# A change to a kernel

A Trainium2 kernel in raw Bass. Each change is traced through the code before it is run; then its result is given, and at the end why.

## The inputs

The reference program's inputs, by name, type and shape:

~~~text
x: float32 [8, 128, 512]
ctx_4096: float32 [8, 128, 512]
L0_attn_Wqk_w: float32 [128, 512]
L0_attn_Wqk_b: float32 [128]
L0_attn_Wv_w: float32 [64, 512]
L0_attn_Wv_b: float32 [64]
L0_attn_Wo_w: float32 [512, 64]
L0_attn_Wo_b: float32 [512]
L0_ffn_W: float32 [512, 512]
L0_ffn_b: float32 [512]
L0_ffn_A: float32 [64, 512]
L0_ffn_B: float32 [512, 64]
L0_ffn_gate_w: float32 [4, 512]
L0_ffn_gate_b: float32 [4]
L1_attn_codes_attn: int32 [4, 512, 512]
L1_attn_scales_attn: float32 [4, 512, 8]
L1_attn_codes_gu: int32 [2, 1792, 512]
L1_attn_scales_gu: float32 [2, 1792, 8]
L1_attn_codes_down: int32 [512, 1792]
L1_attn_scales_down: float32 [512, 28]
L1_attn_lora_A_h: float32 [6, 16, 512]
L1_attn_lora_A_down: float32 [16, 1792]
L1_attn_lora_B_attn: float32 [4, 512, 16]
L1_attn_lora_B_gu: float32 [2, 1792, 16]
L1_attn_lora_B_down: float32 [512, 16]
L1_xattn_Wq: float32 [512, 512]
L1_xattn_bq: float32 [512]
L1_xattn_Wk: float32 [512, 512]
L1_xattn_bk: float32 [512]
L1_ffn_gate_t: int32 [1792, 512]
L1_ffn_up_t: int32 [1792, 512]
L1_ffn_down_t: int32 [512, 1792]
L1_ffn_gate_s: float32 [1792]
L1_ffn_up_s: float32 [1792]
L1_ffn_down_s: float32 [512]
~~~

## The kernel

This version passes the check below. Parts that the changes do not touch are left out, as marked.

~~~python
from contextlib import ExitStack
import numpy as np
import concourse.bass as bass
from concourse import mybir
F32 = mybir.dt.float32
F32R = mybir.dt.float32r
I32 = mybir.dt.int32
ALU = mybir.AluOpType
ACT = mybir.ActivationFunctionType
AX = mybir.AxisListType
P = 128
NT = 8
T = NT * P
D = 512
KD = D // P
# ... lines 16 to 23 stand in the diff
R1 = 16
RG = 2 * R1
O_ROW = 64
DT = -(-NF // 3)
DQ_ROWS = 2 * QR + R1
BLOCK = 64
NB = D // BLOCK
CH = 512
RING = 4
TG = T // 512
LN_EPS = 1e-5
NF4 = np.array([-1.0, -0.6961928009986877, -0.5250730514526367, -0.39491748809814453,
                -0.28444138169288635, -0.18477343022823334, -0.09105003625154495, 0.0,
                0.07958029955625534, 0.16093020141124725, 0.24611230194568634, 0.33791524171829224,
                0.44070982933044434, 0.5626170039176941, 0.7229568362236023, 1.0], np.float32)
def _lines():
    def near(v, n):
        out, up, down = [v], v, v
        for _ in range(n):
            up, down = np.nextafter(up, np.float32(np.inf)), np.nextafter(down, np.float32(-np.inf))
# ... lines 44 to 79 left out
def decoder_kernel(nc, i, out):
# ... lines 81 to 83 left out
    with ctx:
        def sb(name, shape, dt=F32):
            return ctx.enter_context(nc.sbuf_tensor(name, shape, dt))
        def sem(name):
            return ctx.enter_context(nc.semaphore(name))
# ... lines 89 to 96 left out
        wl = sb("wl", [P, 2, 2 * CH], F32R)
        b_gu = sb("b_gu", [3 * RG, 2, 2 * P])
        b_st = sb("b_st", [3 * RG, 2, 2 * P], F32R)
        ah = sb("ah", [P, KD, 3 * RG], F32R)
        al = sb("al", [P, KD, 3 * RG], F32R)
        th = sb("th", [3 * RG, T], F32R)
        ff_s = sb("ff_s", [P, 2, 2])
        arena = sb("arena", [P, NF * T])
        fold = sb("fold", [P, NF, D])
        rbuf = sb("rbuf", [P, 2, D])
        ident = sb("ident", [P, P])
        st = sb("st", [P, 2, 6])
        mv = sb("mv", [P, 2, 2])
        rstd = sb("rstd", [P, 2, 3])
        minus_half = sb("minus_half", [P, 1])
        small = sb("small", [P, 2, 32])
        gate_v = sb("gate_v", [P, 2, 16])
        lm = sb("lm", [P, 2, RMAX])
        lmT = sb("lmT", [P, 2, P])
# ... lines 116 to 122 stand in the diff
        k_b = sb("k_b", [P, KD])
        wb = sb("wb", [P, 2 * KD + 1])
        ones = sb("ones", [1, P])
        ds = sb("ds", [P, D])
        lora_r = ds[0:O_ROW + R1, :]
        kq_s = ds[:, :].rearrange("p (e t) -> p e t", e=KD)
        beta_s = b_gu[0:1, 0, 0:P]
        hT = arena[:, :].rearrange("p (f t) -> p f t", f=NF)
        def carve(memory, start, n):
            return memory[:, start:start + n], start + n
        at = 0
        wsum, at = carve(arena, at, KD * D)
        woT, at = carve(arena, at, KD * D)
# ... lines 136 to 152 stand in the diff
        KQ_F, BETA_F, CTX_F = KD, KD + 1, NF
        kqT, at = carve(arena, 0, KD * T)
        beta, at = carve(arena, at, T)
        assert at <= xT_at
        ctx1, at = carve(arena, xT_at + KD * T, NT * D)
        assert at <= NF * T
        kqT = kqT.rearrange("p (j t) -> p j t", j=KD)
        ctx1 = ctx1.rearrange("p (b c) -> p b c", b=NT)
# ... lines 161 to 181 stand in the diff
        bank = [ctx.enter_context(nc.psum_tensor(f"bank{n}", [P, 512], F32)) for n in range(2)]
        heads_ps = ctx.enter_context(nc.psum_tensor("bank2345", [P, 4, 512], F32))
        bank += [heads_ps[:, n, :] for n in range(4)]
        bank += [ctx.enter_context(nc.psum_tensor(f"bank{n}", [P, 512], F32)) for n in (6, 7)]
        def gate_bank(s, tg):
            return bank[4 * s + tg][:, :]
        def up_bank(s, tg):
            return bank[4 * s + TG + tg][:, :]
# ... lines 190 to 196 stand in the diff
        in_gu = [sem(f"in_gu{n}") for n in range(2)]
        in_ctx1, in_kq, in_wk, in_wq, in_ds = sem("in_xctx"), sem("in_kq"), sem("in_wk"), sem("in_wq"), sem("in_ds")
        in_tgu = [sem(f"in_tgu{n}") for n in range(2)]
        in_tdn = sem("in_tdn")
        consts = sem("consts")
        ident_ready = sem("ident_ready")
        dve_step = sem("dve_step")
        pool_step = sem("pool_step")
        lines_drawn, joined, scaled = sem("lines_drawn"), sem("joined"), sem("scaled")
        hi_ready, w_ready = sem("hi_ready"), sem("w_ready")
        b_hi, b_ready = sem("b_hi"), sem("b_ready")
        a_hi, a_ready, t_ps, t_hi, t_ready = sem("a_hi"), sem("a_ready"), sem("t_ps"), sem("t_hi"), sem("t_ready")
        fold_ready, fold_kept = sem("fold_ready"), sem("fold_kept")
        ln_stats, ln_rstd, ln_sum, ln_done = sem("ln_stats"), sem("ln_rstd"), sem("ln_sum"), sem("ln_done")
# ... lines 211 to 217 stand in the diff
        gate_ps, up_ps, sil_ready, h_ready = (sem(n) for n in ("gate_ps", "up_ps", "sil_ready", "h_ready"))
        dn_hi, dn_ready, hu_used, d_ps = sem("dn_hi"), sem("dn_ready"), sem("hu_used"), sem("d_ps")
        kw_ps, kw_ready, kq_ps, kq_ready, kq_out = (sem(n) for n in ("kw_ps", "kw_ready", "kq_ps", "kq_ready", "kq_out"))
        x_ps, x_max, x_exp, xpT_ps, xpT_ready, xo_ps = (sem(n) for n in ("x_ps", "x_max", "x_exp", "xpT_ps", "xpT_ready", "xo_ps"))
        t_cast, t_gate_ps, t_up_ps, t_sil, t_h = (sem(n) for n in ("t_cast", "t_gate_ps", "t_up_ps", "t_sil", "t_h"))
        t_dhi, t_dlo, t_used, t_d_ps = (sem(n) for n in ("t_dhi", "t_dlo", "t_used", "t_d_ps"))
        out_done = sem("out_done")
        pool_seen, sp_seen = sem("pool_seen"), sem("sp_seen")
        block = ctx.enter_context(nc.Block())
        def chunk_dmas(c):
            return 1 if c < C_O else 3
        def codes_landed(eng, c):
            eng.wait_ge(in_codes[c % RING], 16 * sum(chunk_dmas(n) for n in range(c % RING, c + 1, RING)))
        def gu_slot(s):
# ... lines 232 to 243 stand in the diff
                    sp.dma_start(q_b[:, :], i["q_b"]).then_inc(in_bias, 16)
                    sp.dma_start(k_b[:, :], i["k_b"]).then_inc(in_bias, 16)
                    for c in range(RING):
                        sp.dma_start(codes[:, c, :], i["c_qkv"][c]).then_inc(in_codes[c], 16)
            sp.dma_start(x[:, :, :], i["x"]).then_inc(in_xn, 16)
            sp.dma_start(wo0[0:65, :], i["wo0"]).then_inc(in_wo0, 16)
            sp.dma_start(aT_gu, i["aT_gu"]).then_inc(in_agu, 16)
# ... lines 251 to 253 left out
            sp.dma_start(agT, i["agT"]).then_inc(in_ffn0, 16)
# ... lines 255 to 275 left out
            for c in range(RING, PLAN_END[0] + RING):
                load_chunk(c)
                if c == PLAN_END[0]:
                    sp.wait_ge(qkv_ps, NT)
                    sp.dma_start(wq1, i["wq1"]).then_inc(in_wq, 16)
# ... lines 281 to 284 left out
            sp.wait_ge(o_ps, NT)
# ... lines 286 to 289 left out
            sp.dma_start(w0T, i["w0T"]).then_inc(in_ffn0, 16)
            sp.dma_start(bT0[0:RMAX + 1, :], i["bT0"]).then_inc(in_ffn0, 16)
# ... lines 292 to 342 left out
        @block.tensor
        def _(pe):
            def transpose_tile(b, src, dst, done=xt_ps):
                for k in range(KD):
                    last = pe.transpose(dst[:, k * P:(k + 1) * P], src[:, k * P:(k + 1) * P], ident[:, :])
                last.then_inc(done, 1)
# ... lines 349 to 415 stand in the diff
                if c == 0:
                    pe.wait_ge(p_ready, NT)
                    pe.wait_ge(in_wk, 16 * KD)
                    pe.wait_ge(in_wq, 16)
                for d in range(KD):
                    last = pe.matmul(bank[2 + c][:, :], wk1[d][:, c * P:(c + 1) * P], wq1[:, d, :], start=(d == 0), stop=(d == KD - 1))
                last.then_inc(kw_ps, 1)
            def key_biases():
                for n in range(2 * KD):
                    e = slice(n % KD * P, (n % KD + 1) * P)
                    for d in range(KD):
                        lhs, rhs = (wq1[:, d, e], k_b) if n < KD else (wk1[d][:, e], q_b)
                        pe.matmul(bank[0][:, n:n + 1], lhs, rhs[:, d:d + 1], start=(d == 0), stop=(d == KD - 1))
                for d in range(KD):
                    last = pe.matmul(bank[0][0:1, 2 * KD:2 * KD + 1], q_b[:, d:d + 1], k_b[:, d:d + 1], start=(d == 0), stop=(d == KD - 1))
                last.then_inc(kw_ps, 1)
            pe.wait_ge(ident_ready, 1)
            qkv(0)
            for t in range(NT + 2):
# ... lines 435 to 459 stand in the diff
            def sims(b):
                pe.wait_ge(xt_ready, b + 1)
                pe.wait_ge(in_ctx[b % 2], 32 * (b // 2 + 1))
                if b >= 2:
                    pe.wait_ge(sim_exp, b - 1)
                for k in range(KD):
                    last = pe.matmul(bank[2 + b % 2][:, 0:P], xT[:, k, b * P:(b + 1) * P], ctxT_r[:, b % 2, k, :],
                                     start=(k == 0), stop=(k == KD - 1))
                last.then_inc(sim_ps, 1)
# ... lines 469 to 473 left out
            def keys(b):
# ... lines 475 to 480 left out
                for c in range(KD):
                    last = pe.matmul(bank[7][0:1, 0:P], wb[:, KD + c:KD + c + 1], ctxT_r[:, b % 2, c, :], start=(c == 0), stop=(c == KD - 1))
                last.then_inc(kq_ps, 1)
# ... lines 484 to 493 left out
            def ranks(b):
                pe.wait_ge(xt_ready, NT + b + 1)
# ... lines 496 to 500 left out
                for k in range(KD):
                    last = pe.matmul(bank[b % 2][:, 0:RMAX + NR], xT[:, k, b * P:(b + 1) * P], agT[:, k, :],
                                     start=(k == 0), stop=(k == KD - 1))
                last.then_inc(ag_ps, 1)
# ... lines 505 to 508 left out
            def lora_T(b):
# ... lines 510 to 512 left out
                pe.transpose(bank[7][0:RMAX, 0:P], lm[:, b % 2, :], ident[:, :]).then_inc(lm_ps, 1)
            def lora_out(b):
                pe.wait_ge(lmT_ready, b + 1)
                pe.matmul(bank[2 + b % 2][:, :], lmT[0:RMAX + 1, b % 2, :], bT0[0:RMAX + 1, :], start=False, stop=True).then_inc(f0_ps, 1)
            def attention_lora(n):
# ... lines 518 to 523 left out
                rows = slice(0, 3 * R1) if n < KD else slice(O_ROW, O_ROW + R1)
                pe.matmul(bank[4 + n % 2][:, :], lora_l[rows, j * P:(j + 1) * P], lora_r[rows, :], start=True, stop=True).then_inc(af_ps, 1)
# ... lines 526 to 537 left out
            for c in range(KD):
                for j in range(KD):
                    last = pe.matmul(bank[2 + c][:, :], wsum[:, j, c * P:(c + 1) * P], woT[:, j, :], start=(j == 0), stop=(j == KD - 1))
                last.then_inc(m_ps, 1)
            pe.wait_ge(m_ready, KD)
            def down_lora(j):
                if j >= 2:
                    pe.wait_ge(fold_kept, j - 1)
                rows = slice(QR * (j // DT), QR * (j // DT) + R1)
                pe.matmul(bank[4 + j % 2][:, :], a_d[rows, (j % DT) * P:(j % DT + 1) * P], bT_d[rows, :],
                          start=True, stop=True).then_inc(fold_ready, 1)
            for t in range(NT + 1):
                if t < NT:
                    pe.wait_ge(xt_ready, 2 * NT + t + 1)
                    if t >= 2:
                        pe.wait_ge(x1_ready, t - 1)
                    for k in range(KD):
                        last = pe.matmul(bank[t % 2][:, :], xT[:, k, t * P:(t + 1) * P], mT[:, k, :], start=(k == 0), stop=(k == KD - 1))
                    last.then_inc(x1_ps, 1)
                if t >= 1:
                    pe.wait_ge(x1_ready, t)
                    pe.wait_ge(xt_ready, 3 * NT)
# ... lines 560 to 566 left out
            for tg in range(TG):
                for k in range(KD):
                    for a, xs in ((ah, xh), (ah, xl), (al, xh)):
                        last = pe.matmul(bank[2 + tg][0:3 * RG, :], a[:, k, :], xs[:, k, tg * 512:(tg + 1) * 512],
# ... lines 571 to 590 left out
            def down_tile(half, s, w_sem, w_n, parts, first, last_one, done):
                pe.wait_ge(w_sem, w_n)
                for b in range(half * NT // 2, (half + 1) * NT // 2):
                    for p, (h, wp) in enumerate(parts):
                        last = pe.matmul(bank[b][:, :], h[:, s, b * P:(b + 1) * P], wp[:, s, 0:D],
                                         start=first and p == 0, stop=last_one and p == len(parts) - 1)
                last.then_inc(done, 1)
# ... lines 598 to 626 left out
            def x_probT(b):
# ... lines 628 to 632 left out
                pe.transpose(bank[4][:, 0:P], prob[:, b % 2, :], ident[:, :]).then_inc(xpT_ps, 1)
# ... lines 634 to 656 left out
            def t_gu_tile(s, j):
                pe.wait_ge(t_cast, j + 3)
                for tg in range(TG):
                    cols = slice(tg * 512, (tg + 1) * 512)
                    pe.wait_ge(t_h, 2 * j + tg + 1)
                    for g, dst, done in ((0, gate_bank(s, tg), t_gate_ps), (1, up_bank(s, tg), t_up_ps)):
                        for k in range(KD):
                            c = (2 * k + g) * P
                            pe.matmul(dst, wh[:, s, c:c + P], xh[:, k, cols], start=(k == 0), stop=False)
                            last = pe.matmul(dst, wh[:, s, c:c + P], xl[:, k, cols], start=False, stop=(k == KD - 1))
                        last.then_inc(done, 1)
# ... lines 668 to 675 left out
        def _(act):
            def lines(c, slot):
                for line_n, freed in DRAWN:
# ... lines 679 to 681 left out
                    nc.scalar.activation(line[:, line_n, :], codes[:, slot, :], ACT.Copy, bias=b, scale=a).then_inc(lines_drawn, 1)
# ... lines 683 to 688 left out
            def x_T_out(m, n=6, dst=xT, there=xt_ps, done=xt_ready):
                act.wait_ge(there, m + 1)
                b = m % NT
                nc.scalar.activation(dst[:, :, b * P:(b + 1) * P], bank[n][:, :].rearrange("p (k t) -> p k t", k=KD),
                                     ACT.Copy).then_inc(done, 1)
            def norm_tail(m):
                act.wait_ge(ln_rstd, m + 1)
                nc.scalar.activation(x[:, m % NT, :], rbuf[:, m % 2, :], ACT.Identity, bias=rstd[:, m % 2, 2:3],
                                     scale=rstd[:, m % 2, 1:2]).then_inc(ln_done, 1)
# ... lines 698 to 720 stand in the diff
                    early_lines(c + 1)
                if t == NT:
                    for c, after in enumerate(plan(1, 0)):
                        key_weights_out(c)
                        early_lines(after + 1)
                        if c == 0:
# ... lines 727 to 729 left out
                    nc.scalar.activation(wb[:, 0:2 * KD], bank[0][:, 0:2 * KD], ACT.Copy)
                    nc.scalar.activation(wb[0:1, 2 * KD:2 * KD + 1], bank[0][0:1, 2 * KD:2 * KD + 1], ACT.Copy).then_inc(kw_ready, 1)
                if t == 0:
                    act.wait_ge(in_agu, 16)
                    nc.scalar.activation(ah[:, :, :], aT_gu, ACT.Copy).then_inc(a_hi, 1)
            for t in range(NT + 2):
                if t < NT:
                    act.wait_ge(sim_max, t + 1)
                    nc.scalar.activation(prob[:, t % 2, :], bank[2 + t % 2][:, 0:P], ACT.Exp, bias=small[:, t % 2, 0:1],
                                         scale=float(P) ** -0.5, accum_out=small[:, t % 2, 1:2]).then_inc(sim_exp, 1)
# ... lines 740 to 745 left out
                if t < NT:
# ... lines 747 to 751 left out
                    nc.scalar.activation(beta_s, bank[7][0:1, 0:P], ACT.Identity, bias=wb[0:1, 2 * KD:2 * KD + 1]).then_inc(kq_ready, 1)
            for t in range(NT + 2):
                if 1 <= t <= NT:
# ... lines 755 to 757 left out
                    nc.scalar.activation(lmT[0:RMAX, (t - 1) % 2, :], bank[7][0:RMAX, 0:P], ACT.Copy).then_inc(lmT_ready, 1)
# ... lines 759 to 764 left out
            def gu_hi(s, chunk, half):
                act.wait_ge(scaled, chunk + 1)
                nc.scalar.activation(wh[:, s, half * CH:(half + 1) * CH], wst[:, :], ACT.Copy).then_inc(hi_ready, 1)
            def gu_lora_hi(s):
                nc.scalar.activation(b_st[:, s, :], b_gu[:, s, :], ACT.Copy).then_inc(b_hi, 1)
# ... lines 770 to 773 left out
            for c in range(KD):
                act.wait_ge(m_ps, c + 1)
                nc.scalar.activation(mT[:, c, :], bank[2 + c][:, :], ACT.Copy, scale=1.0 / 3.0).then_inc(m_ready, 1)
# ... lines 777 to 785 left out
            for tg in range(TG):
                act.wait_ge(t_ps, tg + 1)
                nc.scalar.activation(th[:, tg * 512:(tg + 1) * 512], bank[2 + tg][0:3 * RG, :], ACT.Copy).then_inc(t_hi, 1)
# ... lines 789 to 808 left out
            def hidden_hi(half, s, j, done):
                cols = slice(half * 512, (half + 1) * 512)
                nc.scalar.activation(xh[:, s, cols], hT[:, bass.ds(j, 1), cols].rearrange("p o t -> p (o t)"), ACT.Copy).then_inc(done, 1)
# ... lines 812 to 823 left out
            def dn_hi_parts(half, s, j):
                hidden_hi(half, s, j, dn_hi)
                nc.scalar.activation(wh[:, s, 0:D], fold[:, bass.ds(j, 1), :].rearrange("p o c -> p (o c)"), ACT.Copy).then_inc(dn_hi, 1)
# ... lines 827 to 829 left out
            for t in range(NT + 3):
# ... lines 831 to 839 left out
                if t < NT:
# ... lines 841 to 843 left out
                    nc.scalar.activation(prob[:, t % 2, :], bank[2 + t % 2][:, 0:P], ACT.Exp, bias=x_small(t, 0),
                                         scale=float(D) ** -0.5, accum_out=x_small(t, 1)).then_inc(x_exp, 1)
# ... lines 846 to 850 left out
            def t_silu(s, j):
                for tg in range(TG):
                    act.wait_ge(t_gate_ps, 2 * j + tg + 1)
                    nc.scalar.activation(hT[:, bass.ds(j, 1), tg * 512:(tg + 1) * 512].rearrange("p o t -> p (o t)"),
                                         gate_bank(s, tg), ACT.Silu, scale=ff_s[:, s, 0:1]).then_inc(t_sil, 1)
# ... lines 856 to 872 left out
        def _(pool):
            steps = [0]
            def link(ins):
                steps[0] += 1
                ins.then_inc(pool_step, 1)
                pool.wait_ge(pool_step, steps[0])
# ... lines 879 to 882 left out
            def rstd_of(m):
                pool.wait_ge(ln_stats, m + 1)
                link(nc.gpsimd.tensor_scalar(rstd[:, m % 2, 0:1], mv[:, m % 2, 1:2], LN_EPS, None, ALU.add))
                last = nc.gpsimd.tensor_tensor(rstd[:, m % 2, 1:2], rstd[:, m % 2, 0:1], minus_half[:, :], ALU.pow)
                if m < 3 * NT:
                    link(last)
                    last = nc.gpsimd.tensor_scalar(rstd[:, m % 2, 2:3], mv[:, m % 2, 0:1], rstd[:, m % 2, 1:2], -1.0, ALU.mult, ALU.mult)
                last.then_inc(ln_rstd, 1)
# ... lines 891 to 893 left out
        def _(dve):
            steps = [0]
            def link(ins):
                steps[0] += 1
                ins.then_inc(dve_step, 1)
                dve.wait_ge(dve_step, steps[0])
            def f32(m):
                return m.bitcast(F32)
            def join(c, before_last=None):
# ... lines 903 to 924 left out
                nc.vector.scalar_tensor_tensor(wst[:, :], L(7), 0.0, L(3), ALU.max, ALU.add).then_inc(joined, 1)
                dve.wait_ge(joined, base + 7)
            def attention_chunk(c):
                join(c)
                if c >= C_O:
                    nc.vector.tensor_tensor(woT[:, c - C_O, :], wst[:, :], scales[:, c % RING, :], ALU.mult).then_inc(scaled, 1)
# ... lines 931 to 933 left out
                nc.vector.tensor_tensor(put.rearrange("p (b c) -> p b c", b=NB), wst[:, :].rearrange("p (b c) -> p b c", b=NB),
                                        s_qkv[:, c * NB:(c + 1) * NB].unsqueeze(2).to_broadcast([P, NB, BLOCK]), ALU.mult).then_inc(scaled, 1)
# ... lines 936 to 938 left out
            def down_chunk(c):
                join(c)
                nc.vector.tensor_tensor(fold[:, c - C_DN, :], wst[:, :], scales[:, c % RING, :], ALU.mult).then_inc(scaled, 1)
# ... lines 942 to 946 left out
            def ln_head(m, add):
# ... lines 948 to 950 left out
                add(rbuf[:, s, :], x[:, b, :])
                dve.wait_ge(ln_sum, m + 1)
                link(nc.vector.bn_stats(st[:, s, :], rbuf[:, s, :]))
                nc.vector.bn_aggr(mv[:, s, :], st[:, s, :]).then_inc(ln_stats, 1)
            def plus(n):
                return lambda r, xb: nc.vector.tensor_tensor(r, xb, bank[n][:, :], ALU.add).then_inc(ln_sum, 1)
            def x_low(m, n=6):
                dve.wait_ge(xt_ready, m + 1)
# ... lines 959 to 1019 stand in the diff
                    dve.wait_ge(o_ps, t)
# ... lines 1021 to 1028 stand in the diff
                    dve.wait_ge(a_hi, 1)
                    nc.vector.tensor_tensor(al[:, :, :], aT_gu, f32(ah[:, :, :]), ALU.subtract).then_inc(a_ready, 1)
            for t in range(NT + 1):
                if t < NT:
                    s = t % 2
                    dve.wait_ge(sim_ps, t + 1)
                    link(nc.vector.tensor_reduce(small[:, s, 2:3], bank[2 + s][:, 0:P], AX.X, ALU.max))
                    nc.vector.tensor_scalar(small[:, s, 0:1], small[:, s, 2:3], -float(P) ** -0.5, None, ALU.mult).then_inc(sim_max, 1)
# ... lines 1037 to 1039 left out
                if t < NT:
                    dve.wait_ge(sim_exp, t + 1)
                    link(nc.vector.reciprocal(small[:, s, 3:4], small[:, s, 1:2]))
                    nc.vector.tensor_scalar(prob[:, s, :], prob[:, s, :], small[:, s, 3:4], None, ALU.mult).then_inc(sim_p, 1)
                for c in plan(2, t):
                    chunk(c)
            def choose(b):
# ... lines 1047 to 1061 left out
                for n in range(1, NR):
                    last = nc.vector.tensor_scalar(lm[:, s, RANKS[n - 1]:RANKS[n]], ps[:, RANKS[n - 1]:RANKS[n]],
                                                   g[:, 7 + n:8 + n], None, ALU.mult)
                last.then_inc(lm_ready, 1)
            def add_lora(n):
# ... lines 1067 to 1070 left out
                nc.vector.tensor_tensor(dst, dst, bank[4 + n % 2][:, :], ALU.add).then_inc(af_added, 1)
# ... lines 1072 to 1083 left out
            def gu_chunk(c, slot, before_last):
                join(c, before_last)
                nc.vector.tensor_tensor(wst[:, :], wst[:, :], scales[:, slot, :], ALU.mult).then_inc(scaled, 1)
# ... lines 1087 to 1110 left out
            for b in range(NT + 1):
                if b < NT:
# ... lines 1113 to 1117 left out
                    nc.vector.tensor_tensor(rbuf[:, s, :], x[:, b, :], bank[s][:, :], ALU.add).then_inc(x1_ready, 1)
# ... lines 1119 to 1126 left out
                if b < NT:
                    dve.wait_ge(x1_ready, b + 1)
                    nc.vector.tensor_tensor(x[:, b, :], x[:, b, :], rbuf[:, s, :], ALU.add).then_inc(x1_sum, 1)
                for j in range(2 * b, min(2 * b + 2, NF)):
                    dve.wait_ge(fold_ready, j + 1)
                    nc.vector.tensor_tensor(fold[:, j, :], fold[:, j, :], bank[4 + j % 2][:, :], ALU.add).then_inc(fold_kept, 1)
# ... lines 1133 to 1157 left out
            def x2_sum(b):
                nc.vector.tensor_tensor(x[:, b, :], x[:, b, :], bank[b][:, :], ALU.add).then_inc(ln_sum, 1)
# ... lines 1160 to 1165 left out
            def norm_of(m):
                b, s = m % NT, m % 2
                dve.wait_ge(ln_rstd, m + 1)
                nc.vector.tensor_scalar(x[:, b, :], x[:, b, :], mv[:, s, 0:1], rstd[:, s, 1:2],
                                        ALU.subtract, ALU.mult).then_inc(ln_done, 1)
# ... lines 1171 to 1174 left out
            def dn_low_parts(half, s, j):
# ... lines 1176 to 1178 left out
                nc.vector.tensor_tensor(wl[:, s, 0:D], fold[:, bass.ds(j, 1), :].rearrange("p o c -> p (o c)"),
                                        f32(wh[:, s, 0:D]), ALU.subtract).then_inc(dn_ready, 1)
# ... lines 1181 to 1200 left out
            def x_max_of(b):
# ... lines 1202 to 1204 left out
                nc.vector.tensor_scalar(x_small(b, 0), x_small(b, 2), -float(D) ** -0.5, None, ALU.mult).then_inc(x_max, 1)
# ... lines 1206 to 1214 left out
            for t in range(2, NT + 3):
                if t < NT:
                    x_max_of(t)
                if t - 2 < NT:
# ... lines 1219 to 1222 left out
                    nc.vector.scalar_tensor_tensor(x[:, b, :], bank[5 + s][:, :], x_small(b, 3), x[:, b, :],
                                                   ALU.mult, ALU.add).then_inc(ln_sum, 1)
# ... lines 1225 to 1229 left out
            with dve.Fori(0, NF // 2) as n:
                for s in range(2):
                    j = 2 * n + s
                    for tg in range(TG):
# ... lines 1234 to 1236 left out
                        nc.vector.scalar_tensor_tensor(h, up_bank(s, tg), ff_s[:, s, 1:2], h, ALU.mult, ALU.mult).then_inc(t_h, 1)
# ... lines 1238 to 1240 left out
            def last_first(b):
# ... lines 1242 to 1244 left out
                link(nc.vector.tensor_tensor(rbuf[:, b % 2, :], bank[b][:, :], ds[:, :], ALU.mult))
                nc.vector.tensor_tensor(x[:, b, :], x[:, b, :], rbuf[:, b % 2, :], ALU.add).then_inc(ln_sum, 1)
# ... lines 1247 to 1251 left out
                last_first(b)
                if b > NT // 2:
                    last_norm(b - 1)
            last_norm(NT - 1)
def layout(a):
    c = np.ascontiguousarray
    f = {k: np.asarray(v) for k, v in a.items()}
# ... lines 1259 to 1270 stand in the diff
        return c(m.transpose(1, 4, 3, 0, 2).reshape(NF, P, KD * 2 * P))
    sgu = f["L1_attn_scales_gu"].reshape(2, NF, P, KD, 2)
    A, Ba, Bgu = f["L1_attn_lora_A_h"], f["L1_attn_lora_B_attn"], f["L1_attn_lora_B_gu"]
    lora_l, lora_r = np.zeros((O_ROW + R1, D), np.float32), np.zeros((O_ROW + R1, D), np.float32)
    lora_l[:3 * R1], lora_r[:3 * R1] = Ba[:3].transpose(0, 2, 1).reshape(3 * R1, D), A[:3].reshape(3 * R1, D)
    lora_l[O_ROW:], lora_r[O_ROW:] = A[3], Ba[3].T
    b_gu = np.zeros((NF, 3, 2, R1, 2, P), np.float32)
    for g in range(2):
        b_gu[:, :, g, :, g, :] = Bgu[g].reshape(NF, 1, P, R1).transpose(0, 1, 3, 2)
    b_gu = b_gu.reshape(NF, 3 * RG, 2 * P)
    a_d, bT_d = np.zeros((DQ_ROWS, DT * P), np.float32), np.zeros((DQ_ROWS, D), np.float32)
    for n in range(3):
        part = f["L1_attn_lora_A_down"][:, n * DT * P:(n + 1) * DT * P]
        a_d[n * QR:n * QR + R1, :part.shape[1]] = part
# ... lines 1285 to 1292 stand in the diff
        "c_qkv": c(ca[:3].reshape(3 * KD, P, D)), "c_o": c(ca[3].T.reshape(KD, P, D)),
        "s_qkv": c(sa[:3].reshape(3, KD, P, NB).transpose(2, 0, 1, 3).reshape(P, -1)),
        "s_o": c(sa[3].T.reshape(KD, 2, D)), "lora_l": lora_l, "lora_r": lora_r,
        "aT_gu": rows(np.tile(A[4:6].reshape(RG, D).T, 3)), "b_gu": b_gu, "a_d": a_d, "bT_d": bT_d,
        "c_gu": wide(f["L1_attn_codes_gu"][0], f["L1_attn_codes_gu"][1]),
        "s_gu": c(sgu.transpose(1, 4, 3, 0, 2).reshape(NF, 2, 2 * CH)),
        "c_dn": c(f["L1_attn_codes_down"].T.reshape(NF, P, D)), "s_dn": c(f["L1_attn_scales_down"].T.reshape(NF, 2, D)),
        "wk1": f["L1_xattn_Wk"].reshape(KD, P, D), "wq1": rows(f["L1_xattn_Wq"]),
        "q_b": c(f["L1_xattn_bq"].reshape(KD, P).T), "k_b": c(f["L1_xattn_bk"].reshape(KD, P).T),
        "t_gu": wide(f["L1_ffn_gate_t"], f["L1_ffn_up_t"]),
        "ts_gu": c(np.stack([f["L1_ffn_gate_s"], f["L1_ffn_up_s"]], 1).reshape(NF, P, 2)),
        "t_dn": rows(c(f["L1_ffn_down_t"].T)), "ds": f["L1_ffn_down_s"][None],
# ... lines 1305 to 1317 left out
~~~

## The check

Each version is built for the chip and then run in the instruction-level simulator with its race detector on. The run must end, and the outputs must be finite and agree with the reference within bounds. A version can fail by a data race, a semaphore race, a deadlock, NaN or inf, wrong values, a read of memory that it has not written, or a refusal by the build. The simulator fills memory that was never written with NaN and refuses most reads of bytes that still belong to an earlier tile.

## Change 1, to the kernel above

~~~diff
--- before.py
+++ after.py
@@ -16,8 +16,9 @@
 FF = 1792
 NF = FF // P
 HEADS, HD = 8, 8
-NQ = 4
-QR = P // NQ
+HA = HEADS * HD
+HR = HA + HEADS
+QR = 32
 RANKS = (8, 16, 32, 64)
 RMAX = RANKS[-1]
 NR = len(RANKS)
@@ -116,7 +117,10 @@
         probT = lmT
         prob = sb("prob", [P, 2, P])
         s_qkv = sb("s_qkv", [P, 3 * KD * NB])
-        qk_b = sb("qk_b", [P, 4])
+        qk_b = sb("qk_b", [HA, 2])
+        k_bm = sb("k_bm", [HA, HEADS])
+        head_m = sb("head_m", [HR, HEADS])
+        head_s = sb("head_s", [HR, HA])
         v_b = sb("v_b", [P, HEADS * HD])
         g_b = sb("g_b", [P, NR])
         q_b = sb("q_b", [P, KD])
@@ -136,17 +140,19 @@
         shared, at = carve(arena, at, KD * D)
         xT_at = at
         xT, at = carve(arena, at, KD * T)
-        wvT, at = carve(arena, at, KD * 64)
         wo0, at = carve(arena, at, D)
         agT, at = carve(arena, at, KD * (RMAX + NR))
         bT0, at = carve(arena, at, D)
         ctxT_r, at = carve(arena, at, 2 * D)
         bT_d, at = carve(arena, at, D)
         a_d, at = carve(arena, at, DT * P)
-        v1, at = carve(arena, at, 2 * HEADS * (HD + 1))
+        q_a, at = carve(arena, at, 2 * P)
+        rec, at = carve(arena, at, 2 * P)
         assert at <= NF * T
-        wsum, woT, shared, xT, wvT, agT = (m.rearrange("p (j c) -> p j c", j=KD) for m in (wsum, woT, shared, xT, wvT, agT))
-        wqkT = w0T = mT = wq1 = shared
+        qkvT = shared[:, 0:KD * 3 * HA].rearrange("p (j c) -> p j c", j=KD)
+        wsum, woT, shared, xT, agT = (m.rearrange("p (j c) -> p j c", j=KD) for m in (wsum, woT, shared, xT, agT))
+        w0T = mT = wq1 = shared
+        q_a, rec = (m.rearrange("p (s t) -> p s t", s=2) for m in (q_a, rec))
         wk1 = [m[:, 0:D] for m in (bT0, bT_d, a_d, ds)]
         ctxT_r = ctxT_r.rearrange("p (s j c) -> p s j c", s=2, j=KD)
         lora_l = wo0[0:O_ROW + R1, :]
@@ -161,21 +167,17 @@
         fold_flat = fold[:, :, :].rearrange("p f c -> p (f c)")
         t_dn = fold_flat.bitcast(I32).rearrange("p (f c) -> p f c", f=NF)
         at = 0
-        qk, at = carve(fold_flat, at, 2 * 4 * P)
-        q_aug, at = carve(fold_flat, at, 2 * P)
-        mz, at = carve(fold_flat, at, 2 * P)
+        attT, at = carve(fold_flat, at, 2 * P)
+        mz, at = carve(fold_flat, at, P)
+        kx, at = carve(fold_flat, at, 2 * HEADS * P)
         pT, at = carve(fold_flat, at, 2 * HEADS * P)
-        att, at = carve(fold_flat, at, 2 * 64)
-        attT, at = carve(fold_flat, at, 2 * P)
-        qk = qk.rearrange("p (s c t) -> p s c t", s=2, c=4)
-        q_aug = q_aug.rearrange("p (a t) -> p a t", a=2)
-        mz = mz.rearrange("p (a c) -> p a c", a=2)
-        pT = pT.rearrange("p (s j a t) -> p s j a t", s=2, j=NQ, a=2)
-        v1 = v1.rearrange("p (s h e) -> p s h e", s=2, h=HEADS)
-        att = att.rearrange("p (s c) -> p s c", s=2)
-        attT = attT.rearrange("p (s t) -> p s t", s=2)
+        vx, at = carve(fold_flat, at, 2 * HEADS * (HR + HD))
+        attT, kx, pT, vx = (attT.rearrange("p (s t) -> p s t", s=2), kx.rearrange("p (s h t) -> p s h t", s=2, h=HEADS),
+                            pT.rearrange("p (s h t) -> p s h t", s=2, h=HEADS), vx.rearrange("p (s c) -> p s c", s=2))
+        v_own = vx.rearrange("p s (h c) -> p s h c", h=HEADS)[:, :, :, 0:HD]
+        v_ones = vx[:, :, 0:HEADS * (HR + 1)].rearrange("p s (h c) -> p s h c", h=HEADS)[:, :, :, HA]
         KQ_F0, CTX_SLOT = NF - 6, NF - 2
-        assert at <= KQ_F0 * D
+        assert at <= CTX_SLOT * D
         kq_w = fold[:, KQ_F0:KQ_F0 + KD, :]
         ctx_r = fold[:, CTX_SLOT:NF, :]
         aT_gu = rbuf[:, 1, 0:KD * 3 * RG].rearrange("p (j c) -> p j c", j=KD)
@@ -190,7 +192,7 @@
         def x_small(b, n):
             return small[:, b % 2, 4 * (b // 2 % 2) + n:4 * (b // 2 % 2) + n + 1]
         in_x = [sem(f"in_x{n}") for n in range(4)]
-        in_qk, in_v, in_bias, in_xn, in_wo0 = sem("in_qk"), sem("in_v"), sem("in_bias"), sem("in_xn"), sem("in_wo0")
+        in_qk, in_bias, in_xn, in_wo0 = sem("in_qk"), sem("in_bias"), sem("in_xn"), sem("in_wo0")
         in_ffn0, in_lora, in_agu = sem("in_ffn0"), sem("in_lora"), sem("in_agu")
         in_ctx = [sem(f"in_ctx{n}") for n in range(2)]
         in_codes = [sem(f"in_codes{n}") for n in range(RING)]
@@ -211,7 +213,7 @@
         xt_ps, xt_ready, xl_ready, x2_ps, x2_ready = (sem(n) for n in ("xt_ps", "xt_ready", "xl_ready", "x2_ps", "x2_ready"))
         qkv_ps, qk_ready, v_ready = sem("qkv_ps"), sem("qk_ready"), sem("v_ready")
         s_ps, max_ready, max_ps, aug_ready, sT_ps, p_ready = (sem(n) for n in ("s_ps", "max_ready", "max_ps", "aug_ready", "sT_ps", "p_ready"))
-        pv_ps, att_ready, attT_ps, attT_ready, o_ps = (sem(n) for n in ("pv_ps", "att_ready", "attT_ps", "attT_ready", "o_ps"))
+        pv_ps, rec_ready, rb_ps, att_ready, o_ps = (sem(n) for n in ("pv_ps", "rec_ready", "rb_ps", "att_ready", "o_ps"))
         sim_ps, sim_max, sim_exp, sim_p, cx_ps = (sem(n) for n in ("sim_ps", "sim_max", "sim_exp", "sim_p", "cx_ps"))
         ag_ps, lm_ready, lm_ps, lmT_ready, f0_ps = (sem(n) for n in ("ag_ps", "lm_ready", "lm_ps", "lmT_ready", "f0_ps"))
         af_ps, af_added, m_ps, m_ready, x1_ps, x1_ready, x1_sum = (sem(n) for n in ("af_ps", "af_added", "m_ps", "m_ready", "x1_ps", "x1_ready", "x1_sum"))
@@ -232,12 +234,13 @@
             return (C_GU + 2 * s) % RING
         @block.sync
         def _(sp):
-            sp.dma_start(wqkT, i["wqkT"]).then_inc(in_qk, 16)
+            sp.dma_start(qkvT, i["qkvT"]).then_inc(in_qk, 16)
             for n in range(4):
                 sp.dma_start(xT[:, :, 2 * n * P:2 * (n + 1) * P], i["xT"][:, :, 2 * n * P:2 * (n + 1) * P]).then_inc(in_x[n], 16)
                 if n == 0:
-                    sp.dma_start(wvT, i["wvT"]).then_inc(in_v, 16)
                     sp.dma_start(qk_b[:, :], i["qk_b"]).then_inc(in_bias, 16)
+                    sp.dma_start(head_m[:, :], i["head_m"]).then_inc(in_bias, 16)
+                    sp.dma_start(head_s[:, :], i["head_s"]).then_inc(in_bias, 16)
                     sp.dma_start(v_b[:, :], i["v_b"].partition_broadcast(P)).then_inc(in_bias, 16)
                     sp.dma_start(g_b[:, :], i["g_b"].partition_broadcast(P)).then_inc(in_bias, 16)
                     sp.dma_start(s_qkv[:, :], i["s_qkv"]).then_inc(in_bias, 16)
@@ -349,67 +352,58 @@
             def qkv(b):
                 if b == 0:
                     pe.wait_ge(in_qk, 16)
-                    pe.wait_ge(in_v, 16)
                 if b % 2 == 0:
                     pe.wait_ge(in_x[b // 2], 16)
                 if b >= 1:
                     pe.wait_ge(qk_ready, b)
                     pe.wait_ge(v_ready, b)
-                if b >= 2:
-                    pe.wait_ge(att_ready, b - 1)
                 t = slice(b * P, (b + 1) * P)
-                for c in range(4):
+                for n in range(2):
                     for k in range(KD):
-                        pe.matmul(bank[0][:, c * P:(c + 1) * P], wqkT[:, k, c * P:(c + 1) * P], xT[:, k, t],
+                        pe.matmul(bank[0][0:HA, n * P:(n + 1) * P], qkvT[:, k, n * HA:(n + 1) * HA], xT[:, k, t],
                                   start=(k == 0), stop=(k == KD - 1))
                 for k in range(KD):
-                    last = pe.matmul(bank[1][:, 0:64], xT[:, k, t], wvT[:, k, :], start=(k == 0), stop=(k == KD - 1))
+                    last = pe.matmul(bank[0][:, 2 * P:2 * P + HA], xT[:, k, t], qkvT[:, k, 2 * HA:3 * HA], start=(k == 0), stop=(k == KD - 1))
                 last.then_inc(qkv_ps, 1)
             def scores(b):
                 pe.wait_ge(qk_ready, b + 1)
-                if b >= 1:
-                    pe.wait_ge(p_ready, b)
-                for a in range(2):
-                    for j in range(NQ):
-                        q = slice(QR * j, QR * (j + 1))
-                        last = pe.matmul(bank[2 + j][:, a * P:(a + 1) * P], qk[q, b % 2, a, :], qk[q, b % 2, 2 + a, :],
-                                         start=True, stop=True)
+                if b >= 2:
+                    pe.wait_ge(p_ready, b - 1)
+                for n in range(2):
+                    last = pe.matmul(bank[2 + 2 * (b % 2) + n][:, :], q_a[0:HA, b % 2, :],
+                                     kx[0:HA, b % 2, 4 * n:4 * n + 4, :].rearrange("p h t -> p (h t)"), start=True, stop=True)
                 last.then_inc(s_ps, 1)
             def max_rows(b):
                 pe.wait_ge(max_ready, b + 1)
                 if b >= 2:
                     pe.wait_ge(ln_sum, b - 1)
-                for a in range(2):
-                    last = pe.transpose(bank[7][:, a * P:(a + 1) * P], mz[:, a, :], ident[:, :])
-                last.then_inc(max_ps, 1)
+                pe.transpose(bank[7][0:HR, 0:P], mz[:, 0:HR], ident[:, :]).then_inc(max_ps, 1)
             def scores_T(b):
                 pe.wait_ge(aug_ready, b + 1)
-                for a in range(2):
-                    for j in range(NQ):
-                        q = slice(QR * j, QR * (j + 1))
-                        last = pe.matmul(bank[2 + j][:, a * P:(a + 1) * P], qk[q, b % 2, 2 + a, :], q_aug[q, a, :],
-                                         start=True, stop=True)
+                for h in range(HEADS):
+                    last = pe.matmul(bank[2 + 2 * (b % 2) + h // 4][:, h % 4 * P:(h % 4 + 1) * P], kx[0:HR, b % 2, h, :], q_a[0:HR, b % 2, :],
+                                     start=True, stop=True)
                 last.then_inc(sT_ps, 1)
             def heads_out(b):
                 pe.wait_ge(p_ready, b + 1)
-                pe.wait_ge(v_ready, min(b + 2, NT))
+                pe.wait_ge(v_ready, b + 1)
+                if b >= 1:
+                    pe.wait_ge(att_ready, b)
                 for h in range(HEADS):
-                    last = pe.matmul(bank[1][:, h * (HD + 1):(h + 1) * (HD + 1)], pT[:, b % 2, h % NQ, h // NQ, :],
-                                     v1[:, b % 2, h, :], start=True, stop=True)
+                    last = pe.matmul(bank[1][0:HR, 0:P], vx[:, b % 2, h * HR:(h + 1) * HR], pT[:, b % 2, h, :],
+                                     start=(h == 0), stop=(h == HEADS - 1))
                 last.then_inc(pv_ps, 1)
-            def heads_T(b):
+            def spread_sums(b):
+                pe.wait_ge(rec_ready, b + 1)
+                pe.matmul(bank[1][0:HA, P:2 * P], head_s[HA:HR, :], rec[HA:HR, b % 2, :], start=True, stop=True).then_inc(rb_ps, 1)
+            def o_proj(b):
                 pe.wait_ge(att_ready, b + 1)
-                if b >= 1:
-                    pe.wait_ge(xt_ready, b)
-                pe.transpose(bank[6][0:64, 0:P], att[:, b % 2, :], ident[:, :]).then_inc(attT_ps, 1)
-            def o_proj(b):
-                pe.wait_ge(attT_ready, b + 1)
                 if b == 0:
                     pe.wait_ge(in_wo0, 16)
-                pe.matmul(bank[7][:, :], attT[0:65, b % 2, :], wo0[0:65, :], start=True, stop=True).then_inc(o_ps, 1)
+                pe.matmul(bank[7][:, :], attT[0:HA + 1, b % 2, :], wo0[0:HA + 1, :], start=True, stop=True).then_inc(o_ps, 1)
             def x_T(layer, b):
                 pe.wait_ge(ln_done, layer * NT + b + 1)
-                if layer:
+                if layer or b:
                     pe.wait_ge(xt_ready, layer * NT + b)
                 transpose_tile(b, x[:, b, :], bank[6])
             def key_weights(c):
@@ -435,25 +429,22 @@
                 if t < NT:
                     scores(t)
                 if t >= 2:
-                    pe.wait_ge(attT_ready, t - 1)
                     x_T(0, t - 2)
+                if t + 1 < NT:
+                    qkv(t + 1)
+                if t < NT:
+                    max_rows(t)
+                if 1 <= t <= NT:
+                    spread_sums(t - 1)
                 if t == NT:
                     key_weights(0)
-                if t + 1 < NT:
-                    qkv(t + 1)
-                if t < NT:
-                    max_rows(t)
-                if 1 <= t <= NT:
-                    heads_T(t - 1)
-                if t == NT:
-                    key_weights(1)
                 if t < NT:
                     scores_T(t)
                 if 1 <= t <= NT:
                     o_proj(t - 1)
                 if t == NT:
-                    key_weights(2)
-                    key_weights(3)
+                    for c in range(1, KD):
+                        key_weights(c)
                     key_biases()
                 if t < NT:
                     heads_out(t)
@@ -698,23 +689,30 @@
             def key_weights_out(c):
                 act.wait_ge(kw_ps, c + 1)
                 nc.scalar.activation(kq_w[:, c, :], bank[2 + c][:, :], ACT.Copy).then_inc(kw_ready, 1)
+            def qk_out(b):
+                act.wait_ge(qkv_ps, b + 1)
+                if b == 0:
+                    act.wait_ge(consts, 1)
+                if b >= 2:
+                    act.wait_ge(sT_ps, b - 1)
+                nc.scalar.activation(q_a[0:HA, b % 2, :], bank[0][0:HA, 0:P], ACT.Identity, bias=qk_b[:, 0:1])
+                for h in range(HEADS):
+                    last = nc.scalar.activation(kx[0:HA, b % 2, h, :], bank[0][0:HA, P:2 * P], ACT.Identity,
+                                                bias=k_bm[:, h:h + 1], scale=head_m[0:HA, h:h + 1])
+                last.then_inc(qk_ready, 1)
+            qk_out(0)
             early_lines(0)
             for t in range(NT + 2):
                 if t >= 2:
                     x_T_out(t - 2)
-                if 1 <= t <= NT:
-                    act.wait_ge(attT_ps, t)
-                    if t == 1:
-                        act.wait_ge(consts, 1)
-                    if t >= 3:
-                        act.wait_ge(o_ps, t - 2)
-                    nc.scalar.activation(attT[0:64, (t - 1) % 2, :], bank[6][0:64, 0:P], ACT.Copy).then_inc(attT_ready, 1)
+                if t + 1 < NT:
+                    qk_out(t + 1)
                 if t < NT:
                     act.wait_ge(sT_ps, t + 1)
                     if t >= 2:
                         act.wait_ge(pv_ps, t - 1)
-                    nc.scalar.activation(pT[:, t % 2, :, :, :].rearrange("p j a t -> p j (a t)"), heads_ps[:, :, 0:2 * P],
-                                         ACT.Exp).then_inc(p_ready, 1)
+                    nc.scalar.activation(pT[:, t % 2, :, :].rearrange("p h t -> p (h t)"),
+                                         heads_ps[:, 2 * (t % 2):2 * (t % 2) + 2, :].rearrange("p n c -> p (n c)"), ACT.Exp).then_inc(p_ready, 1)
                     if t >= 1:
                         norm_tail(t - 1)
                 for c in plan(0, t):
@@ -959,61 +957,61 @@
                 cols = slice(m % NT * P, (m % NT + 1) * P)
                 nc.vector.tensor_tensor(xl[:, :, cols], bank[n][:, :].rearrange("p (k t) -> p k t", k=KD),
                                         f32(xh[:, :, cols]), ALU.subtract).then_inc(xl_ready, 1)
-            nc.vector.memset(attT[64:65, :, :], 1.0)
-            nc.vector.memset(lmT[64:65, :, :], 1.0)
-            nc.vector.memset(mz[:, :, :], 0.0)
+            nc.vector.memset(attT[HA:HA + 1, :, :], 1.0)
+            nc.vector.memset(lmT[RMAX:RMAX + 1, :, :], 1.0)
+            nc.vector.memset(mz[:, :], 0.0)
             nc.vector.memset(ones[:, :], 1.0)
-            nc.vector.memset(v1[:, :, :, HD:HD + 1], 1.0).then_inc(consts, 1)
+            link(nc.vector.memset(vx[:, :, :], 0.0))
+            nc.vector.memset(v_ones, 1.0)
+            dve.wait_ge(in_bias, 16 * 8)
+            nc.vector.tensor_scalar(k_bm[:, :], head_m[0:HA, :], qk_b[:, 1:2], None, ALU.mult).then_inc(consts, 1)
+            for n in range(2):
+                nc.vector.tensor_copy(kx[HA:HR, n, :, :], head_m[HA:HR, :].unsqueeze(2).to_broadcast([HEADS, HEADS, P]))
             nc.vector.sem_inc(h_ready, 4)
             nc.vector.sem_inc(up_ps, 2)
             nc.vector.sem_inc(b_ready, 2)
             nc.vector.sem_inc(t_h, 4)
             nc.vector.sem_inc(t_cast, 2)
-            dve.wait_ge(consts, 1)
-            def qkv_out(b):
+            def v_out(b):
                 dve.wait_ge(qkv_ps, b + 1)
                 if b >= 2:
-                    dve.wait_ge(sT_ps, b - 1)
                     dve.wait_ge(pv_ps, b - 1)
-                if b == 0:
-                    dve.wait_ge(in_bias, 16 * 6)
-                nc.vector.tensor_tensor(qk[:, b % 2, :, :], bank[0][:, :].rearrange("p (c t) -> p c t", c=4),
-                                        qk_b[:, :].unsqueeze(2).to_broadcast([P, 4, P]), ALU.add).then_inc(qk_ready, 1)
-                nc.vector.tensor_tensor(v1[:, b % 2, :, 0:HD], bank[1][:, 0:64].rearrange("p (h e) -> p h e", h=HEADS),
+                nc.vector.tensor_tensor(v_own[:, b % 2, :, :], bank[0][:, 2 * P:2 * P + HA].rearrange("p (h e) -> p h e", h=HEADS),
                                         v_b[:, :].rearrange("p (h e) -> p h e", h=HEADS), ALU.add).then_inc(v_ready, 1)
             def row_max(b):
                 dve.wait_ge(s_ps, b + 1)
                 s = b % 2
-                link(nc.vector.tensor_reduce(small[:, s, 0:8].rearrange("p (j a) -> p j a", j=NQ),
-                                             heads_ps[:, :, 0:2 * P].rearrange("p j (a k) -> p j a k", a=2), AX.X, ALU.max))
+                link(nc.vector.tensor_reduce(small[:, s, 0:HEADS].rearrange("p (n h) -> p n h", n=2),
+                                             heads_ps[:, 2 * s:2 * s + 2, :].rearrange("p n (h k) -> p n h k", h=4), AX.X, ALU.max))
                 if b >= 1:
                     dve.wait_ge(max_ps, b)
-                nc.vector.tensor_scalar(mz[:, :, :].rearrange("p a (j r) -> p a j r", j=NQ)[:, :, :, HD],
-                                        small[:, s, 0:8].rearrange("p (j a) -> p a j", j=NQ), -1.0, None, ALU.mult).then_inc(max_ready, 1)
+                nc.vector.tensor_scalar(mz[:, HA:HR], small[:, s, 0:HEADS], -1.0, None, ALU.mult).then_inc(max_ready, 1)
             def augment(b):
                 dve.wait_ge(max_ps, b + 1)
-                if b >= 1:
-                    dve.wait_ge(sT_ps, b)
-                nc.vector.tensor_tensor(q_aug, qk[:, b % 2, 0:2, :], bank[7][:, 0:2 * P].rearrange("p (a t) -> p a t", a=2),
-                                        ALU.add).then_inc(aug_ready, 1)
+                if b >= 2:
+                    dve.wait_ge(sT_ps, b - 1)
+                nc.vector.tensor_copy(q_a[HA:HR, b % 2, :], bank[7][HA:HR, 0:P]).then_inc(aug_ready, 1)
+            def invert_sums(b):
+                dve.wait_ge(pv_ps, b + 1)
+                nc.vector.reciprocal(rec[HA:HR, b % 2, :], bank[1][HA:HR, 0:P]).then_inc(rec_ready, 1)
+                if b >= 2:
+                    dve.wait_ge(o_ps, b - 1)
+                link(nc.vector.tensor_copy(attT[0:HA, b % 2, :], bank[1][0:HA, 0:P]))
             def normalise_heads(b):
-                dve.wait_ge(pv_ps, b + 1)
-                s = b % 2
-                o = bank[1][:, 0:HEADS * (HD + 1)].rearrange("p (h e) -> p h e", h=HEADS)
-                link(nc.vector.reciprocal(small[:, s, 8:16], o[:, :, HD]))
-                link(nc.vector.tensor_scalar(small[:, s, 16:24], small[:, s, 8:16], float(D // HEADS) ** -0.5, None, ALU.mult))
-                if b >= 2:
-                    dve.wait_ge(attT_ps, b - 1)
-                nc.vector.tensor_tensor(att[:, s, :].rearrange("p (h e) -> p h e", h=HEADS), o[:, :, 0:HD],
-                                        small[:, s, 16:24].unsqueeze(2).to_broadcast([P, HEADS, HD]), ALU.mult).then_inc(att_ready, 1)
-            qkv_out(0)
+                dve.wait_ge(rb_ps, b + 1)
+                nc.vector.tensor_tensor(attT[0:HA, b % 2, :], attT[0:HA, b % 2, :], bank[1][0:HA, P:2 * P], ALU.mult).then_inc(att_ready, 1)
+            v_out(0)
             for t in range(NT + 1):
+                if t >= 1:
+                    invert_sums(t - 1)
                 if t < NT:
                     row_max(t)
                 if t + 1 < NT:
-                    qkv_out(t + 1)
+                    v_out(t + 1)
                 if t < NT:
                     augment(t)
+                if t >= 1:
+                    normalise_heads(t - 1)
                 for c in plan(0, t)[:1] if t < NT else plan(1, 0)[:1]:
                     chunk(c)
                 if t >= 1:
@@ -1021,8 +1019,6 @@
                     if t == 1:
                         dve.wait_ge(in_xn, 16)
                     ln_head(t - 1, plus(7))
-                if t < NT:
-                    normalise_heads(t)
                 for c in plan(0, t)[1:] if t < NT else plan(1, 0)[1:]:
                     chunk(c)
                 if t == 0:
@@ -1259,12 +1255,12 @@
     def rows(m, n=P):
         return c(m.reshape(-1, n, m.shape[-1]).transpose(1, 0, 2))
     x2, ctx2 = f["x"].reshape(T, D), f["ctx_4096"].reshape(T, D)
-    wqk = f["L0_attn_Wqk_w"].reshape(2, NQ, HD, 2, D)
-    wqkT = np.zeros((D, 2, 2, NQ, QR), np.float32)
-    wqkT[..., :HD] = wqk.transpose(4, 3, 0, 1, 2)
-    qk_b = np.zeros((NQ, QR, 2, 2), np.float32)
-    qk_b[:, :HD] = f["L0_attn_Wqk_b"].reshape(2, NQ, HD, 2).transpose(1, 2, 3, 0)
-    qk_b[:, HD, 1, :] = 1.0
+    wqk = f["L0_attn_Wqk_w"].reshape(HA, 2, D)
+    qkv = np.concatenate([wqk[:, 0], wqk[:, 1], f["L0_attn_Wv_w"]])
+    heads = np.arange(HEADS)
+    head_m = np.concatenate([np.repeat(heads, HD), heads])[:, None] == heads
+    head_s = np.zeros((HR, HA), np.float32)
+    head_s[HA:] = (heads[:, None] == np.repeat(heads, HD)) * HA ** -0.5
     ca, sa = f["L1_attn_codes_attn"], f["L1_attn_scales_attn"]
     def wide(g, u):
         m = np.stack([g, u]).reshape(2, NF, P, KD, P)
@@ -1285,8 +1281,8 @@
         bT_d[n * QR:n * QR + R1] = f["L1_attn_lora_B_down"].T
     return {
         "x": rows(x2), "xT": rows(c(x2.T)), "ctx": rows(ctx2), "ctxT": rows(c(ctx2.T)),
-        "wqkT": rows(wqkT.reshape(D, 4 * P)), "qk_b": c(qk_b.reshape(P, 4)),
-        "wvT": rows(c(f["L0_attn_Wv_w"].T)), "v_b": f["L0_attn_Wv_b"][None],
+        "qkvT": rows(c(qkv.T)), "qk_b": f["L0_attn_Wqk_b"].reshape(HA, 2), "v_b": f["L0_attn_Wv_b"][None],
+        "head_m": head_m.astype(np.float32), "head_s": head_s,
         "wo0": np.concatenate([f["L0_attn_Wo_w"].T, f["L0_attn_Wo_b"][None]]),
         "w0T": rows(c(f["L0_ffn_W"].T)), "agT": rows(np.concatenate([f["L0_ffn_A"].T, f["L0_ffn_gate_w"].T], 1)),
         "bT0": np.concatenate([f["L0_ffn_B"].T, f["L0_ffn_b"][None]]), "g_b": f["L0_ffn_gate_b"][None],
~~~

### Trace

**Step 1. Hunks in order.**
- Constants: `HA`=64, `HR`=72, `QR`=32; `NQ` goes.
- SBUF: `qk_b` becomes [64,2]; `k_bm`, `head_m`, `head_s` are new.
- Arena: `wvT` and `v1` go; `q_a` and `rec` come; `qkvT` lies in `shared`.
- Fold: `attT`, `mz`, `kx`, `pT`, `vx`; the bound becomes `CTX_SLOT * D`.
- Semaphores: `in_v`, `attT_ps`, `attT_ready` go; `rec_ready`, `rb_ps` come.
- SP: one `qkvT` load and two more `in_bias` loads.
- PE: q, k, v all in bank 0; scores alternate banks 2,3 and 4,5; `heads_out` and `spread_sums` share bank 1.
- ACT: `qk_out`. DVE: `v_out`, `invert_sums`, a new `normalise_heads`. `layout`: new weights.

**Step 2. Space.** Arena words: 6144 + 4096 + 512 + 272 + 512 + 1024 + 512 + 640 + 256 + 256 = 14224, against `NF * T` = 14336. Fold: 256 + 128 + 2048 + 2048 + 1280 = 5760, against 12·512 = 6144. Both asserts hold. The named tensors grow by 312 bytes a partition; the full total cannot be formed from the printed lines.

**Step 3. Does the looser fold bound hurt?** `kq_w` is words 4096 to 6143, so it covers slot 1 of `pT` from head 5 and all of `vx`. Its writer `key_weights_out(0)` runs after `act.wait_ge(kw_ps, c + 1)`. That increment comes from `key_weights(0)` at t=8, behind `heads_out(7)` on PE. The Trainium skill's TensorE page says matmuls complete in program order, so the last readers are finished.

**Step 4. First writers.** The `in_bias` loads are qk_b, head_m, head_s, v_b, g_b, s_qkv, q_b, k_b: eight, matching `16 * 8`. ACT reads `head_m`, `qk_b` and `k_bm` after `consts`, which sits on the `k_bm` instruction, after that wait. `kx[HA:HR]` is written after `consts`, but its reader `scores_T` waits on `aug_ready`, a later DVE increment. `vx` is cleared under `link`, then gets `v_ones`; `heads_out` waits on `v_ready`. `rec` and `q_a` rows 64 to 71 are written before `rec_ready` and `aug_ready`. No NaN source appears.

**Step 5. Arithmetic.** In slot s, `v_own` for head h is at 80h; block h starts at 72h, so v falls on columns 8h to 8h+7. `v_ones` at 73h+64 falls on column 64+h. Accumulating eight heads gives rows 0 to 63 of outputs and rows 64 to 71 of sums. `kx` is head_m·k + head_m·bias, with a one in row 64+h for head h, meeting −max in `q_a` row 64+h. `head_s` carries 64^-0.5, equal to the old `float(D // HEADS) ** -0.5`. Values agree.

**Step 6. Operand legality.** Partition starts are 0 or 64. `head_s[HA:HR]` and `rec[HA:HR]` both start at 64. The widest matmul is 512 fp32 columns, one bank. `heads_out` opens with start at h=0 and no other start in bank 1 comes before h=7, so its accumulation bits survive.

**Step 7. Slot reuse.** `qk_out(2)` rewrites slot 0 after `sT_ps` 1, so both score passes of tile 0 have finished. `scores(2)` rewrites banks 2,3 after `p_ready` 1. `augment(2)` waits for `sT_ps` 1. `invert_sums(2)` waits for `o_ps` 1 before rewriting `attT` slot 0. `max_rows(2)` waits for `ln_sum` 1 before rewriting bank 7, and `o_proj(0)` follows `scores_T(1)`, whose `aug_ready` 2 covers the DVE read of bank 7. In this loop bank 6 now serves only `x_T`, with `xt_ready` for b≥1.

**Step 8. Can the queues block?**
- t=0: `qkv(0)`, `qk_out(0)`, `v_out(0)`, `scores(0)`, `qkv(1)`, `row_max(0)`, `max_rows(0)`, `augment(0)`, `scores_T(0)`; ACT passes `qk_out(1)` and reaches exp.
- t=1: DVE does `invert_sums(0)`, `row_max(1)`, `v_out(2)`, `augment(1)`, then waits for `rb_ps` 1; PE posts it after `max_rows(1)`.
- t=5: `x_T(0, 3)` needs `ln_done` 4 from ACT's trip 4, already issued.
- t=8: `x_T(0, 6)` needs `ln_done` 7 from ACT's trip 7; `spread_sums(7)` precedes `key_weights(0)`, so `normalise_heads(7)` is served.

No cycle is visible. The inner waits of `join` and `lines` are left out.

**Step 9. Bank 1, PE against DVE.** `reciprocal(...).then_inc(rec_ready, 1)` fires before `link(nc.vector.tensor_copy(attT[0:HA, b % 2, :], bank[1][0:HA, 0:P]))`. `spread_sums(b)` waits only for `rec_ready` and writes `bank[1][0:HA, P:2 * P]`: other columns, but the same bank and partitions 0 to 63. Can they overlap? For t=1 to 7, PE passes `max_rows(t)` first, whose `max_ready` t+1 comes from `row_max(t)`, which DVE issues after the linked copy. Those seven trips are ordered.

**Step 10. The last trip.** At t=8 there is no `max_rows` and no `row_max`. PE does `x_T(0, 6)`, waiting for `ln_done` 7 and `xt_ready` 6, neither of which depends on `invert_sums(7)`. Then `rec_ready` 8 releases `spread_sums(7)`. On DVE the copy of tile 7 waits only for `o_ps` 6, met in the previous trip. Nothing orders this PE write against that DVE read. The skill's PSUM page calls such a pair on one bank and quadrant a collision even at disjoint columns, with wrong data for the reader.

**Step 11. Bank 0, ACT against DVE.** Both `qk_out(b)` and `v_out(b)` start from `qkv_ps` b+1. ACT reads `bank[0][0:HA, 0:2 * P]` in nine instructions, and DVE reads `bank[0][:, 2 * P:2 * P + HA]`. For b=1, ACT at t=0 has passed `early_lines(0)` and DVE has passed `row_max(0)`; no wait links them. The same PSUM page counts read against read as a collision too. This recurs for most tiles. Before the change DVE alone read banks 0 and 1 here.

**Step 12. Weighing.** Space, values, initialisation, slots and progress all close. Two unordered same-bank pairs remain: bank 0 between ACT and DVE reads in most trips, and bank 1 between the matmul of `spread_sums(7)` and the DVE copy. Bytes are disjoint in both, so a detector that looks only at bytes would see neither; one that holds PSUM by bank should meet bank 0 first, or bank 1 at the last tile if it ignores paired reads. The forecast is a PSUM bank conflict, with considerable doubt about how strictly banks are checked.

Verdict before the run: it fails with a data race (chance of passing: 47 in 100).

### Result

The version failed with a data race.

~~~text
PsumBankConflict: PSUM bank conflict (core 0): Activation READ(bank0) and the earlier DVE READ(bank0) both use PSUM bank 0, partitions 0-31, and nothing orders them: the earlier instruction is DVE instruction #10 and engine Activation is only synchronized with DVE instructions through #7.
Prior Instruction I-4077 : DVE TensorTensor wait:S[qkv_ps]>=1 out=[dt.float32@fold_set+4480:[[7168, 128], [80, 8], [1, 8]]] in=[dt.float32@bank0_set+256:[[512, 128], [1, 64]], dt.float32@v_b_set:[[64, 128], [1, 64]]] op=AluOpType.add  update:S[v_ready]++1
Current Instruction I-2284 : ACT Activation wait:S[consts]>=1 out=[dt.float32@arena_set+13712:[[14336, 64], [1, 128]]] in=[dt.float32@bank0_set:[[512, 64], [1, 128]], dt.float32@qk_b_set:[[2, 64], [1, 1]], 1, 0] func=ActivationFunctionType.Identity 
~~~

## Trying a fix

Step 11 found this pair: ACT's bank 0 read in `qk_out(0)` and DVE instruction #10, `v_out(0)`, share partitions 0-31, with ACT synchronized only through #7. `v_out(b)` must wait for `qk_ready` b+1. Step 10's bank 1 slip needs `rec_ready` after the linked copy.

~~~diff
--- before.py
+++ after.py
@@ -974,4 +974,5 @@
             nc.vector.sem_inc(t_cast, 2)
             def v_out(b):
+                dve.wait_ge(qk_ready, b + 1)
                 dve.wait_ge(qkv_ps, b + 1)
                 if b >= 2:
@@ -994,8 +995,8 @@
             def invert_sums(b):
                 dve.wait_ge(pv_ps, b + 1)
-                nc.vector.reciprocal(rec[HA:HR, b % 2, :], bank[1][HA:HR, 0:P]).then_inc(rec_ready, 1)
                 if b >= 2:
                     dve.wait_ge(o_ps, b - 1)
                 link(nc.vector.tensor_copy(attT[0:HA, b % 2, :], bank[1][0:HA, 0:P]))
+                nc.vector.reciprocal(rec[HA:HR, b % 2, :], bank[1][HA:HR, 0:P]).then_inc(rec_ready, 1)
             def normalise_heads(b):
                 dve.wait_ge(rb_ps, b + 1)
~~~

ACT finishes its nine reads before DVE reads bank 0, and `qkv(b + 1)` still waits for both. The linked copy and reciprocal finish before `spread_sums(b)` writes bank 1. The new wait could block DVE, but `qk_out(t + 1)` needs only `sT_ps` t and PE work ahead of `max_rows(t)`. The left-out waits in `early_lines`, and a later conflict hidden by this first stop, remain the main risks. Chance of passing: 85 in 100.

The patched version passed the check.

The run confirms the bank 0 order and that the new wait does not block DVE; no run tested the bank 1 hunk alone, and the patched version was not run on a chip. It cures the fault, giving up the overlap of the two bank 0 reads and an earlier `rec_ready`. The forecast's "needs only" is too narrow: before `qk_out(t + 1)`, ACT's queue also holds `norm_tail(t - 2)`, which waits for `ln_rstd` t-1, for t of 2 or more.

## Why change 1 failed

The deciding rule comes from the message and from the Trainium skill's PSUM page: two engines on one bank and quadrant collide, read against read included, at any columns. Before the change `qkv_out` read banks 0 and 1 on DVE alone, in one queue. A chip would be harmed if the reads overlap in time: that page measured the pairing raising the error and returning wrong data. This kernel on a chip is not run.

The trace in hindsight. The forecast before the run was right, and step 11 decided it. It argued from b=1; the message shows b=0 already, where `consts` orders only the DVE work through `k_bm`. The result settles step 12's doubt: the checker holds PSUM by bank and counts reads against reads.

Steps 9 and 10 named a second fault in bank 1. No run shows it, but the code supports it. The patched version lacks it: the copy, still under `link`, now precedes the reciprocal that posts `rec_ready`.

Step 2's full total and step 8's `join` and `lines` rested on left-out lines, as stated; for b=1, step 11 also passes `early_lines(0)`, whose body is left out.

To carry over. When a change moves one reader of a PSUM bank to another engine, look for a wait between the two engines' accesses to each bank and quadrant, even where both only read and their columns differ; a shared producer semaphore orders neither.
